# A change to a kernel

A Trainium2 kernel in raw Bass. Each change is traced through the code before it is run; then its result is given, and at the end why.

## The inputs

From the reference program:

~~~python
kernel_name = 'mk_cond_seq_d1_seqx_r4_5a38b0'
_drawn_inputs = setup_inputs
def setup_inputs(seed: int=0):
    np.random.seed(seed)
    _w = jnp.asarray
    def _rec_inputs():
        import jax
        import jax.numpy as jnp
        _rk = jax.random.key(seed)
        x = -0.0003929 + 0.9999 * jax.random.normal(jax.random.fold_in(_rk, 1), (16, 256, 256), jnp.float32)
        _lenS = 256 - jax.random.randint(jax.random.fold_in(_rk, 7), (16,), 0, max(1, 256 // 4) + 1, jnp.int32)
        _lenS2 = 256 - jax.random.randint(jax.random.fold_in(_rk, 8), (16,), 0, max(1, 256 // 4) + 1, jnp.int32)
        cond_256 = -0.0209273 + 1.04763 * jax.random.normal(jax.random.fold_in(_rk, 11), (16, 64), jnp.float32)
        return (x, cond_256)
    x, cond_256 = _rec_inputs()
    def _L0_cond_setup():
        import jax, jax.numpy as jnp
        import numpy as np
        EPS = 1e-06
        def act_quant(x):
            scale = 127.0 / jnp.clip(jnp.max(jnp.abs(x), axis=-1, keepdims=True), 1e-05, None)
            return jnp.clip(jnp.round(x * scale), -128.0, 127.0) / scale
        def weight_quant(w):
            scale = 1.0 / jnp.clip(jnp.mean(jnp.abs(w)), 1e-05, None)
            return jnp.clip(jnp.round(w * scale), -1.0, 1.0) / scale
        key = jax.random.key(seed)
        k0, k1, k2, k3, k4 = jax.random.split(key, 5)
        B, S, D, FF, C = (4, 1024, 256, 1024, 64)
        return {'x': jax.random.normal(k0, (B, S, D), jnp.float32), 'cond': jax.random.normal(k1, (B, C), jnp.float32), 'norm_w': jax.random.normal(k2, (D, C), jnp.float32) * 0.02, 'up_w': jax.random.normal(k3, (2 * FF, D), jnp.float32) * 0.02, 'down_w': jax.random.normal(k4, (D, FF), jnp.float32) * 0.02}
    _L0_cond_all = _L0_cond_setup()
    _L0_cond_in = {k: v for k, v in _L0_cond_all.items() if k in ('norm_w', 'up_w', 'down_w')}
    del _L0_cond_all
    return {'x': x, 'cond_256': cond_256, 'L0_cond_norm_w': _L0_cond_in['norm_w'], 'L0_cond_up_w': _L0_cond_in['up_w'], 'L0_cond_down_w': _L0_cond_in['down_w']}
def setup_inputs(seed=0):
    import zlib
    import numpy as np
    out = dict(_drawn_inputs(seed))
    spreads = {}
    factors = {'cond_256': 8.0, 'L0_cond_norm_w': 8.0}
    for name, (base, spread) in spreads.items():
        noise = np.random.default_rng([zlib.crc32(name.encode()), seed]).standard_normal(out[name].shape)
        drawn = base * np.exp(spread * noise) if base else spread * noise
        out[name] = jnp.asarray(drawn.astype(out[name].dtype))
    for name, factor in factors.items():
        out[name] = (out[name] * factor).astype(out[name].dtype)
    return out
~~~

## The kernel

This version passes the check below.

~~~python
from contextlib import ExitStack
import concourse.bass as bass
from concourse import mybir
P = 128
F32 = mybir.dt.float32
F32R = mybir.dt.float32r
BF16 = mybir.dt.bfloat16
FP16 = mybir.dt.float16
I32 = mybir.dt.int32
ALU = mybir.AluOpType
ACT = mybir.ActivationFunctionType
AX = mybir.AxisListType
EPS = 1e-6
CLIP = 1e-5
QMAX = 127.0
ROUND = 1.5 * 2.0 ** 23
FP16_BIAS = 1536.0
ROUND_FP16 = ROUND + 0x6600
WARM_UP = 9
RSQRT_SEED = float(0x5F3759DF)
RSQRT_STEPS = 3
def gated_ffn(nc, x_rows, x_cols, cond_norm_t, up_t, down_t, out_rows):
    bodies, _, K, body_tokens = x_cols.shape
    batches, _, per_batch, D = x_rows.shape
    C = cond_norm_t.shape[0]
    UP_BLOCKS, BLOCK = up_t.shape[1], up_t.shape[3]
    HALVES = UP_BLOCKS // 2
    FF = HALVES * BLOCK
    FCH = FF // P
    TILES = body_tokens // P
    ROWS = TILES // per_batch
    TOK = per_batch * P
    assert K * P == D and FCH * P == FF and bodies * ROWS == batches
    with ExitStack() as ctx:
        def sb(name, shape, dt):
            return ctx.enter_context(nc.sbuf_tensor(name, shape, dt))
        def psum(name, shape, dt):
            return ctx.enter_context(nc.psum_tensor(name, shape, dt))
        def sem(name):
            return ctx.enter_context(nc.semaphore(name))
        x_sb = sb("x_sb", [P, batches, per_batch, D], F32)
        xt_sb = sb("xt_sb", [P, bodies, K, body_tokens], F32)
        up_sb = sb("up_sb", [P, UP_BLOCKS, K, BLOCK], F32)
        down_sb = sb("down_sb", [P, FCH, D], F32)
        cond_norm_sb = sb("cond_norm_sb", [C, batches + D], F32)
        cond_sb = cond_norm_sb[:, 0:batches]
        norm_sb = cond_norm_sb[:, batches:batches + D].rearrange("c (k p) -> c k p", k=K)
        up_hi = sb("up_hi", [P, UP_BLOCKS, K, BLOCK], F32R)
        up_lo = sb("up_lo", [P, UP_BLOCKS, K, BLOCK], F32R)
        xs_hi = sb("xs_hi", [P, ROWS, K, TOK], F32R)
        xs_lo = sb("xs_lo", [P, ROWS, K, TOK], F32R)
        down_round = sb("down_round", [P, FCH, D], F32)
        down_abs = sb("down_abs", [P, FCH, D], F32)
        down_q = sb("down_q", [P, FCH, D], BF16)
        h_q = sb("h_q", [P, 2, FCH, P], BF16)
        gelu = sb("gelu", [P, HALVES, BLOCK], F32)
        h = sb("h", [P, 2, FF + 1], F32)
        h_round = sb("h_round", [P, 2, FF], F32)
        h_int = sb("h_int", [P, 2, FF], BF16)
        scale_sb = sb("scale_sb", [P, K, batches], F32)
        ones = sb("ones", [P, P], F32)
        round_bias = sb("round_bias", [P, 1], F32)
        last_round_bias = sb("last_round_bias", [P, 1], F32)
        ident = sb("ident", [P, P], FP16)
        warm = sb("warm", [P, BLOCK], BF16)
        square = sb("square", [P, TILES, D], F32)
        sumsq = sb("sumsq", [P, TILES], F32)
        ms = sb("ms", [P, TILES], F32)
        rs = sb("rs", [P, TILES], F32)
        rs_quant = sb("rs_quant", [P, TILES], F32)
        rs_next = sb("rs_next", [P, TILES], F32)
        newton = sb("newton", [P, TILES], F32)
        absmax = sb("absmax", [P, 1], F32)
        rowmax = sb("rowmax", [P, 2], F32)
        inverse = sb("inverse", [P, 1], F32)
        quant = sb("quant", [P, 2], F32)
        dequant = sb("dequant", [P, 2], F32)
        down_sum = sb("down_sum", [P, 1], F32)
        down_mean = sb("down_mean", [P, 1], F32)
        down_scale = sb("down_scale", [P, 1], F32)
        down_factor = sb("down_factor", [P, 1], F32)
        gate_ps = [psum(f"gate_ps{c}", [P, BLOCK], F32) for c in range(HALVES)]
        val_ps = [psum(f"val_ps{c}", [P, BLOCK], F32) for c in range(HALVES)]
        last_turn_ps = [ps[:, :].bitcast(FP16) for ps in gate_ps]
        setup_ps = psum("setup_ps", [P, 512], F32)
        y_ps = [psum(f"y_ps{n}", [P, 512], F32) for n in range(2)]
        cond_loaded = sem("cond_loaded")
        up_loaded = [[sem(f"up_loaded{n}{k}") for k in range(K)] for n in range(UP_BLOCKS)]
        down_loaded = sem("down_loaded")
        xt_first_loaded = sem("xt_first_loaded")
        x_first_loaded = sem("x_first_loaded")
        xt_loaded = sem("xt_loaded")
        x_loaded = sem("x_loaded")
        stored = sem("stored")
        sp_passed = sem("sp_passed")
        pool_passed = sem("pool_passed")
        ones_ready = sem("ones_ready")
        bias_ready = sem("bias_ready")
        warm_ready = sem("warm_ready")
        ident_zero = sem("ident_zero")
        ident_ready = sem("ident_ready")
        scale_ps_ready = sem("scale_ps_ready")
        scale_ready = sem("scale_ready")
        up_hi_ready = sem("up_hi_ready")
        up_lo_ready = sem("up_lo_ready")
        down_sum_ready = sem("down_sum_ready")
        down_sum_ps_ready = sem("down_sum_ps_ready")
        down_step = sem("down_step")
        down_scale_ready = sem("down_scale_ready")
        down_round_ready = sem("down_round_ready")
        down_clip_ready = sem("down_clip_ready")
        down_q_ready = sem("down_q_ready")
        sumsq_ready = sem("sumsq_ready")
        newton_step = sem("newton_step")
        ms_ready = sem("ms_ready")
        rs_ready = sem("rs_ready")
        xs_hi_ready = sem("xs_hi_ready")
        xs_ready = sem("xs_ready")
        gate_ready = sem("gate_ready")
        val_ready = sem("val_ready")
        gelu_ready = sem("gelu_ready")
        h_ready = sem("h_ready")
        absmax_ready = sem("absmax_ready")
        rowmax_ready = sem("rowmax_ready")
        inverse_ready = sem("inverse_ready")
        quant_ready = sem("quant_ready")
        dequant_ready = sem("dequant_ready")
        round_ready = sem("round_ready")
        h_int_ready = sem("h_int_ready")
        turned = [sem(f"turned{n}") for n in range(2)]
        y_ready = sem("y_ready")
        y_done = sem("y_done")
        last_rounded = [sem(f"last_rounded{c}") for c in range(HALVES)]
        last_turned = [sem(f"last_turned{c}") for c in range(HALVES)]
        last_h_q_ready = [sem(f"last_h_q_ready{c}") for c in range(HALVES)]
        block = ctx.enter_context(nc.Block())
        def wait_alone(engine, semaphore, value, passed):
            engine.wait_ge(semaphore, value)
            engine.sem_inc(passed, 1)
        def of_slot(i, j):
            return i * (TILES // 2) + j // 2
        def before(i, j):
            return (i, j - 1) if j >= 1 else (i - 1, j - 1 + TILES)
        def two_before(i, j):
            return before(*before(i, j))
        @block.sync
        def _(sp):
            def load_body(i):
                sp.wait_ge(xt_loaded, 16 * i)
                sp.wait_ge(x_loaded, 16 * i)
                sp.dma_start(x_sb[:, bass.ds(i * ROWS, ROWS), :, :],
                             x_rows[bass.ds(i * ROWS, ROWS)].rearrange("b p j d -> p b j d"))\
                    .then_inc(x_loaded, 16)
                sp.dma_start(xt_sb[:, bass.ds(i, 1), :, :].rearrange("p o k t -> p (o k t)"),
                             x_cols[bass.ds(i, 1)].rearrange("o p k t -> p (o k t)"))\
                    .then_inc(xt_loaded, 16)
            def store_row(b):
                sp.wait_ge(y_done, (b + 1) * per_batch)
                sp.dma_start(out_rows[bass.ds(b, 1)].rearrange("o p j d -> (o p) (j d)"),
                             x_sb[:, bass.ds(b, 1), :, :].rearrange("p o j d -> p (o j d)")).then_inc(stored, 16)
            def turn(t, slot, reused):
                if reused:
                    wait_alone(sp, y_ready, t - 1, sp_passed)
                wait_alone(sp, h_int_ready, t + 1, sp_passed)
                sp.dma_start_transpose(h_q[:, slot, :, :], h_int[:, slot, :]).then_inc(turned[slot], 16)
            def body(i, first, load, last):
                for j in range(TILES):
                    if not (last and j == TILES - 1):
                        turn(i * TILES + j, j % 2, not (first and j < 2))
                    if j % per_batch == 1 and not (first and j == 1):
                        store_row(i * ROWS + j // per_batch - 1)
                    if load and j == 1:
                        load_body(i + 2)
            sp.dma_start(cond_norm_sb[:, :], cond_norm_t).then_inc(cond_loaded, 16)
            sp.dma_start(xt_sb[:, 0, :, 0:TOK], x_cols[0, :, :, 0:TOK]).then_inc(xt_first_loaded, 16)
            sp.dma_start(x_sb[:, 0, :, :], x_rows[0]).then_inc(x_first_loaded, 16)
            for n in range(UP_BLOCKS):
                for k in range(K):
                    sp.dma_start(up_sb[:, n, k, :], up_t[:, n, k, :]).then_inc(up_loaded[n][k], 16)
            sp.dma_start(down_sb[:, :, :], down_t).then_inc(down_loaded, 16)
            sp.dma_start(xt_sb[:, 0, :, TOK:body_tokens], x_cols[0, :, :, TOK:body_tokens]).then_inc(xt_loaded, 16)
            sp.dma_start(x_sb[:, 1, :, :], x_rows[1]).then_inc(x_loaded, 16)
            load_body(1)
            body(0, True, True, False)
            with sp.Fori(1, bodies - 2) as i:
                body(i, False, True, False)
            body(bodies - 2, False, False, False)
            body(bodies - 1, False, False, True)
            for j in range(per_batch):
                sp.wait_ge(y_done, (batches - 1) * per_batch + j + 1)
                sp.dma_start(out_rows[batches - 1, :, j, :], x_sb[:, batches - 1, j, :]).then_inc(stored, 16)
            sp.wait_ge(stored, 16 * (batches - 1 + per_batch))
        @block.gpsimd
        def _(pool):
            def rsqrt(chain, tiles):
                v, y, w = ms[:, tiles], rs_next[:, tiles], newton[:, tiles]
                steps = 1 + 4 * RSQRT_STEPS
                nc.gpsimd.tensor_scalar(v, sumsq[:, tiles], 1.0 / D, EPS, ALU.mult, ALU.add).then_inc(ms_ready, 1)
                pool_wait(ms_ready, chain + 1)
                nc.gpsimd.tensor_scalar(y.bitcast(I32), v.bitcast(I32), -0.5, RSQRT_SEED, ALU.mult, ALU.add)\
                    .then_inc(newton_step, 1)
                for n in range(RSQRT_STEPS):
                    at = chain * steps + 4 * n
                    pool_wait(newton_step, at + 1)
                    nc.gpsimd.tensor_tensor(w, y, y, ALU.mult).then_inc(newton_step, 1)
                    pool_wait(newton_step, at + 2)
                    nc.gpsimd.tensor_tensor(w, w, v, ALU.mult).then_inc(newton_step, 1)
                    pool_wait(newton_step, at + 3)
                    nc.gpsimd.tensor_scalar(w, w, -0.5, 1.5, ALU.mult, ALU.add).then_inc(newton_step, 1)
                    pool_wait(newton_step, at + 4)
                    nc.gpsimd.tensor_tensor(y, w, y, ALU.mult).then_inc(newton_step, 1)
                pool_wait(newton_step, (chain + 1) * steps)
            def use_rs(tiles):
                nc.gpsimd.tensor_scalar(rs_quant[:, tiles], rs_next[:, tiles], QMAX, None, ALU.mult)\
                    .then_inc(rs_ready, 1)
                nc.gpsimd.tensor_copy(rs[:, tiles], rs_next[:, tiles]).then_inc(rs_ready, 1)
            def pool_wait(semaphore, value):
                wait_alone(pool, semaphore, value, pool_passed)
            nc.gpsimd.memset(round_bias[:, :], ROUND).then_inc(bias_ready, 1)
            nc.gpsimd.memset(last_round_bias[:, :], ROUND_FP16).then_inc(bias_ready, 1)
            nc.gpsimd.memset(warm[:, :], 0.0).then_inc(warm_ready, 1)
            nc.gpsimd.memset(ones[:, :], 1.0).then_inc(ones_ready, 1)
            nc.gpsimd.memset(ident[:, :], 0.0).then_inc(ident_zero, 1)
            pool.wait_ge(ident_zero, 1)
            nc.gpsimd.affine_select(out=ident[:, :], in_=ident[:, :], compare_op=ALU.not_equal, fill=1.0,
                                    base=0, pattern=[[-1, P]], channel_multiplier=1).then_inc(ident_ready, 1)
            early, late = slice(0, TILES // 2), slice(TILES // 2, TILES)
            pool.wait_ge(sumsq_ready, TILES // 2)
            rsqrt(0, early)
            use_rs(early)
            pool.wait_ge(down_loaded, 16)
            pool.wait_ge(down_scale_ready, 1)
            nc.gpsimd.tensor_scalar(down_round[:, :, :], down_sb[:, :, :], down_scale[:, :], ROUND,
                                    ALU.mult, ALU.add).then_inc(down_round_ready, 1)
            pool.wait_ge(sumsq_ready, TILES)
            rsqrt(1, late)
            use_rs(late)
            with pool.Fori(1, bodies) as i:
                pool_wait(sumsq_ready, (i + 1) * TILES)
                rsqrt(i + 1, slice(0, TILES))
                pool_wait(quant_ready, i * TILES - TILES // 2)
                use_rs(early)
                pool_wait(quant_ready, i * TILES)
                use_rs(late)
        @block.tensor
        def _(pe):
            def parts(b_slot, j):
                tokens = slice((j % per_batch) * P, (j % per_batch + 1) * P)
                for k in range(K):
                    yield k, xs_hi[:, b_slot, k, tokens], up_hi
                    yield k, xs_hi[:, b_slot, k, tokens], up_lo
                    yield k, xs_lo[:, b_slot, k, tokens], up_hi
            def up_product(out, j, n, done, wait_parts):
                every = list(parts(j // per_batch, j))
                for m, (k, x_part, up_part) in enumerate(every):
                    if wait_parts and m % (len(every) // K) == 0:
                        pe.wait_ge(up_lo_ready, n * K + k + 1)
                    mm = nc.tensor.matmul(out[:, :], x_part, up_part[:, n, k, :],
                                          start=(m == 0), stop=(m == len(every) - 1))
                mm.then_inc(done, 1)
            def gate_half(i, j, c, first):
                t = i * TILES + j
                if not (first and j == 0):
                    pe.wait_ge(gelu_ready, HALVES * (t - 1) + c + 1)
                up_product(gate_ps[c], j, 2 * c, gate_ready, first and j == 0)
            def val_half(i, j, c, first):
                t = i * TILES + j
                if not (first and j == 0):
                    pe.wait_ge(h_ready, HALVES * (t - 1) + c + 1)
                up_product(val_ps[c], j, 2 * c + 1, val_ready, first and j == 0)
            def down_product(i, j, reused):
                t, slot = i * TILES + j, j % 2
                pe.wait_ge(turned[slot], 16 * (of_slot(i, j) + 1))
                if reused:
                    pe.wait_ge(y_done, t - 1)
                for n in range(FCH):
                    mm = nc.tensor.matmul(y_ps[slot][:, 0:D], h_q[:, slot, n, :], down_q[:, n, :],
                                          start=(n == 0), stop=(n == FCH - 1))
                mm.then_inc(y_ready, 1)
            def body(i, first):
                for j in range(TILES):
                    t = i * TILES + j
                    if j % per_batch == 0:
                        pe.wait_ge(xs_ready, i * ROWS + j // per_batch + 1)
                    gate_half(i, j, 0, first)
                    val_half(i, j, 0, first)
                    if first and j == 1:
                        pe.wait_ge(ones_ready, 1)
                        pe.wait_ge(down_sum_ready, 1)
                        nc.tensor.matmul(setup_ps[:, 0:1], ones[:, :], down_sum[:, :], start=True, stop=True)\
                            .then_inc(down_sum_ps_ready, 1)
                    gate_half(i, j, 1, first)
                    if not (first and j < 2):
                        if first and j == 2:
                            pe.wait_ge(down_q_ready, 1)
                        down_product(*two_before(i, j), not (first and j < 4))
                    val_half(i, j, 1, first)
            pe.wait_ge(cond_loaded, 16)
            for k in range(K):
                mm = nc.tensor.matmul(setup_ps[:, k * batches:(k + 1) * batches], norm_sb[:, k, :], cond_sb,
                                      start=True, stop=True)
            mm.then_inc(scale_ps_ready, 1)
            pe.wait_ge(warm_ready, 1)
            for n in range(WARM_UP):
                nc.tensor.matmul(y_ps[0][:, :], warm[:, 0:P], warm[:, :], start=True, stop=True)
            body(0, True)
            with pe.Fori(1, bodies) as i:
                body(i, False)
            down_product(bodies - 1, TILES - 2, True)
            pe.wait_ge(ident_ready, 1)
            slot = (TILES - 1) % 2
            low = h_round[:, slot, :].bitcast(FP16).rearrange("p (f two) -> p f two", two=2)[:, :, 0]
            half = FCH // HALVES
            for c in range(HALVES):
                pe.wait_ge(last_rounded[c], 1)
                for n in range(half):
                    f = c * half + n
                    mm = nc.tensor.transpose(last_turn_ps[c][:, n * P:(n + 1) * P], low[:, f * P:(f + 1) * P],
                                             ident[:, :])
                mm.then_inc(last_turned[c], 1)
            pe.wait_ge(y_done, bodies * TILES - 2)
            for c in range(HALVES):
                pe.wait_ge(last_h_q_ready[c], 1)
                for n in range(half):
                    f = c * half + n
                    mm = nc.tensor.matmul(y_ps[slot][:, 0:D], h_q[:, slot, f, :], down_q[:, f, :],
                                          start=(f == 0), stop=(f == FCH - 1))
            mm.then_inc(y_ready, 1)
        @block.scalar
        def _(act):
            def sum_of_squares(i, j):
                row = x_sb[:, bass.ds(i * ROWS + j // per_batch, 1), j % per_batch, :]\
                    .rearrange("p o d -> p (o d)")
                nc.scalar.activation(square[:, j, :], row, ACT.Square,
                                     accum_out=sumsq[:, j:j + 1]).then_inc(sumsq_ready, 1)
            def gelu_half(i, j, c, first):
                t = i * TILES + j
                act.wait_ge(gate_ready, HALVES * t + c + 1)
                if c == 0 and j in (0, TILES // 2):
                    act.wait_ge(rs_ready, 4 * i + (2 if j == 0 else 4))
                if not (first and j == 0):
                    act.wait_ge(h_ready, HALVES * (t - 1) + c + 1)
                nc.scalar.activation(gelu[:, c, :], gate_ps[c][:, :], ACT.Gelu,
                                     scale=rs[:, j:j + 1]).then_inc(gelu_ready, 1)
            def round_rows(t, slot, reused):
                act.wait_ge(quant_ready, t + 1)
                if reused:
                    act.wait_ge(h_int_ready, t - 1)
                nc.scalar.activation(h_round[:, slot, :], h[:, slot, 0:FF], ACT.Identity,
                                     scale=quant[:, slot:slot + 1], bias=round_bias[:, :])\
                    .then_inc(round_ready, 1)
            def body(i, first, last):
                for j in range(TILES):
                    t = i * TILES + j
                    if j == 2 and not last:
                        act.wait_ge(x_loaded, 16 * (i + 2))
                        act.wait_ge(ms_ready, i + 2)
                    gelu_half(i, j, 0, first)
                    if not (first and j == 0):
                        round_rows(t - 1, (j - 1) % 2, not (first and j < 3))
                    if j == 2 and not last:
                        for n in range(TILES):
                            sum_of_squares(i + 1, n)
                    if first and j == 1:
                        act.wait_ge(x_loaded, 16)
                        for n in range(TILES // 2, TILES):
                            sum_of_squares(i, n)
                    gelu_half(i, j, 1, first)
                    if first and j == 0:
                        act.wait_ge(down_loaded, 16)
                        nc.scalar.activation(down_abs[:, :, :], down_sb[:, :, :], ACT.Abs,
                                             accum_out=down_sum[:, :]).then_inc(down_sum_ready, 1)
                    if first and j == 1:
                        act.wait_ge(down_clip_ready, 1)
                        nc.scalar.activation(down_q[:, :, :], down_round[:, :, :], ACT.Copy, bias=-ROUND)\
                            .then_inc(down_q_ready, 1)
            act.wait_ge(bias_ready, 1)
            nc.scalar.activation(gelu[:, 0, 0:1], round_bias[:, :], ACT.Gelu)
            act.wait_ge(x_first_loaded, 16)
            for j in range(TILES // 2):
                sum_of_squares(0, j)
            for n in range(UP_BLOCKS):
                for k in range(K):
                    act.wait_ge(up_loaded[n][k], 16)
                    nc.scalar.activation(up_hi[:, n, k, :], up_sb[:, n, k, :], ACT.Copy).then_inc(up_hi_ready, 1)
            body(0, True, False)
            with act.Fori(1, bodies - 1) as i:
                body(i, False, False)
            body(bodies - 1, False, True)
            last = bodies * TILES - 1
            slot = last % 2
            act.wait_ge(quant_ready, last + 1)
            act.wait_ge(h_int_ready, last - 1)
            nc.scalar.activation(h_round[:, slot, 0:BLOCK], h[:, slot, 0:BLOCK], ACT.Identity,
                                 scale=quant[:, slot:slot + 1], bias=last_round_bias[:, :])\
                .then_inc(last_rounded[0], 1)
            act.wait_ge(last_turned[0], 1)
            act.wait_ge(y_ready, last - 1)
            nc.scalar.activation(h_q[:, slot, 0:FCH // HALVES, :].rearrange("p n t -> p (n t)"),
                                 last_turn_ps[0][:, 0:BLOCK], ACT.Copy, bias=-FP16_BIAS)\
                .then_inc(last_h_q_ready[0], 1)
        @block.vector
        def _(dve):
            def scaled_parts(i, row, reused):
                b = i * ROWS + row
                if reused:
                    dve.wait_ge(xt_loaded, 16 * (i + 1))
                if reused:
                    dve.wait_ge(val_ready, (b - ROWS + 1) * per_batch * HALVES)
                tokens = slice(row * TOK, (row + 1) * TOK)
                for k in range(K):
                    xt = xt_sb[:, bass.ds(i, 1), k, tokens].rearrange("p o t -> p (o t)")
                    nc.vector.tensor_scalar(xs_hi[:, row, k, :], xt, scale_sb[:, k, bass.ds(b, 1)], None, ALU.mult)\
                        .then_inc(xs_hi_ready, 1)
                for k in range(K):
                    xt = xt_sb[:, bass.ds(i, 1), k, tokens].rearrange("p o t -> p (o t)")
                    dve.wait_ge(xs_hi_ready, b * K + k + 1)
                    ins = nc.vector.scalar_tensor_tensor(xs_lo[:, row, k, :], xt, scale_sb[:, k, bass.ds(b, 1)],
                                                         xs_hi[:, row, k, :].bitcast(F32), ALU.mult, ALU.subtract)
                ins.then_inc(xs_ready, 1)
            def h_half(i, j, c, first):
                t = i * TILES + j
                slot = j % 2
                columns = slice(c * BLOCK, (c + 1) * BLOCK)
                dve.wait_ge(val_ready, HALVES * t + c + 1)
                dve.wait_ge(gelu_ready, HALVES * t + c + 1)
                if c == 0 and not (first and j < 2):
                    dve.wait_ge(round_ready, t - 1)
                nc.vector.tensor_tensor(h[:, slot, columns], val_ps[c][:, :], gelu[:, c, :], ALU.mult)\
                    .then_inc(h_ready, 1)
                dve.wait_ge(h_ready, HALVES * t + c + 1)
                if c == 0:
                    nc.vector.tensor_reduce(h[:, slot, FF:FF + 1], h[:, slot, columns], AX.X, ALU.max,
                                            apply_absolute_value=True).then_inc(absmax_ready, 1)
                else:
                    dve.wait_ge(absmax_ready, HALVES * t + 1)
                    nc.vector.tensor_reduce(absmax[:, :], h[:, slot, BLOCK:FF + 1], AX.X, ALU.max,
                                            apply_absolute_value=True).then_inc(absmax_ready, 1)
            def row_factors(i, j):
                t = i * TILES + j
                slot = j % 2
                dve.wait_ge(absmax_ready, HALVES * (t + 1))
                nc.vector.tensor_scalar(rowmax[:, slot:slot + 1], absmax[:, :], rs[:, j:j + 1], CLIP, ALU.mult, ALU.max)\
                    .then_inc(rowmax_ready, 1)
                if j in (0, TILES // 2):
                    dve.wait_ge(rs_ready, 4 * i + (2 if j == 0 else 4))
                dve.wait_ge(rowmax_ready, t + 1)
                nc.vector.reciprocal(inverse[:, :], rowmax[:, slot:slot + 1]).then_inc(inverse_ready, 1)
                dve.wait_ge(inverse_ready, t + 1)
                nc.vector.tensor_tensor(quant[:, slot:slot + 1], rs_quant[:, j:j + 1], inverse[:, :], ALU.mult)\
                    .then_inc(quant_ready, 1)
            def row_results(t, slot):
                nc.vector.tensor_scalar(dequant[:, slot:slot + 1], rowmax[:, slot:slot + 1], down_factor[:, :],
                                        None, ALU.mult).then_inc(dequant_ready, 1)
            def integers(i, j, reused):
                t, slot = i * TILES + j, j % 2
                dve.wait_ge(round_ready, t + 1)
                if reused:
                    dve.wait_ge(turned[slot], 16 * of_slot(i, j))
                nc.vector.tensor_scalar(h_int[:, slot, :], h_round[:, slot, :], -ROUND, None, ALU.add)\
                    .then_inc(h_int_ready, 1)
            def result(i, j):
                t = i * TILES + j
                row = x_sb[:, bass.ds(i * ROWS + j // per_batch, 1), j % per_batch, :]\
                    .rearrange("p o d -> p (o d)")
                dve.wait_ge(y_ready, t + 1)
                dve.wait_ge(dequant_ready, t + 1)
                nc.vector.scalar_tensor_tensor(row, y_ps[j % 2][:, 0:D], dequant[:, j % 2:j % 2 + 1], row,
                                               ALU.mult, ALU.add).then_inc(y_done, 1)
            def body(i, first, last):
                for j in range(TILES):
                    t = i * TILES + j
                    h_half(i, j, 0, first)
                    if not (first and j == 0):
                        integers(*before(i, j), not (first and j < 3))
                        row_results(t - 1, (j - 1) % 2)
                    if first and j == 1:
                        dve.wait_ge(down_round_ready, 1)
                        nc.vector.tensor_scalar(down_round[:, :, :], down_round[:, :, :], ROUND + 1.0, ROUND - 1.0,
                                                ALU.min, ALU.max).then_inc(down_clip_ready, 1)
                    if j == 0 and not first:
                        scaled_parts(i, 1, True)
                    if j == per_batch and not last:
                        scaled_parts(i + 1, 0, True)
                    h_half(i, j, 1, first)
                    row_factors(i, j)
                    if last and j == TILES - 1:
                        slot = j % 2
                        dve.wait_ge(quant_ready, bodies * TILES)
                        dve.wait_ge(h_int_ready, bodies * TILES - 2)
                        nc.vector.tensor_scalar(h_round[:, slot, BLOCK:FF], h[:, slot, BLOCK:FF],
                                                quant[:, slot:slot + 1], ROUND_FP16, ALU.mult, ALU.add)\
                            .then_inc(last_rounded[1], 1)
                    if first and j == 0:
                        down_weights_scale()
                        dve.wait_ge(xt_loaded, 16)
                        scaled_parts(i, 1, False)
                    if not (first and j < 2):
                        result(*two_before(i, j))
            def down_weights_scale():
                dve.wait_ge(down_sum_ps_ready, 1)
                nc.vector.tensor_scalar(down_mean[:, :], setup_ps[:, 0:1], 1.0 / (FF * D), CLIP, ALU.mult, ALU.max)\
                    .then_inc(down_step, 1)
                dve.wait_ge(down_step, 1)
                nc.vector.reciprocal(down_scale[:, :], down_mean[:, :]).then_inc(down_scale_ready, 1)
                nc.vector.tensor_scalar(down_factor[:, :], down_mean[:, :], 1.0 / QMAX, None, ALU.mult)\
                    .then_inc(down_step, 1)
                dve.wait_ge(down_step, 2)
            dve.wait_ge(scale_ps_ready, 1)
            nc.vector.tensor_scalar(scale_sb[:, :, :].rearrange("p k b -> p (k b)"), setup_ps[:, 0:K * batches],
                                    1.0, None, ALU.add).then_inc(scale_ready, 1)
            dve.wait_ge(scale_ready, 1)
            dve.wait_ge(xt_first_loaded, 16)
            scaled_parts(0, 0, False)
            for n in range(UP_BLOCKS):
                for k in range(K):
                    dve.wait_ge(up_hi_ready, n * K + k + 1)
                    nc.vector.tensor_tensor(up_lo[:, n, k, :], up_sb[:, n, k, :], up_hi[:, n, k, :].bitcast(F32),
                                            ALU.subtract).then_inc(up_lo_ready, 1)
            body(0, True, False)
            with dve.Fori(1, bodies - 1) as i:
                body(i, False, False)
            body(bodies - 1, False, True)
            last = bodies * TILES - 1
            dve.wait_ge(y_done, last - 1)
            row_results(last, last % 2)
            result(bodies - 1, TILES - 2)
            dve.wait_ge(last_turned[1], 1)
            dve.wait_ge(y_ready, last - 1)
            nc.vector.tensor_scalar(h_q[:, last % 2, FCH // HALVES:FCH, :].rearrange("p n t -> p (n t)"),
                                    last_turn_ps[1][:, 0:BLOCK], -FP16_BIAS, None, ALU.add)\
                .then_inc(last_h_q_ready[1], 1)
            result(bodies - 1, TILES - 1)
def kernel(x, cond_256, L0_cond_norm_w, L0_cond_up_w, L0_cond_down_w):
    import numpy as np
    import concourse.bacc as bacc
    from concourse.bass_utils import run_bass_kernel_spmd
    x, cond, norm_w, up_w, down_w = (np.asarray(a) for a in (x, cond_256, L0_cond_norm_w, L0_cond_up_w,
                                                             L0_cond_down_w))
    batches, seq, d = x.shape
    ff = down_w.shape[1]
    per_batch, k, half, body_rows = seq // P, d // P, ff // 2, 2
    x_rows = x.reshape(batches, P, per_batch, d)
    x_cols = x_rows.reshape(batches // body_rows, body_rows, P, per_batch, k, P).transpose(0, 5, 4, 1, 3, 2)
    x_cols = x_cols.reshape(batches // body_rows, P, k, body_rows * seq)
    up_t = up_w.reshape(2, 2, half, k, P)[::-1].transpose(4, 1, 0, 3, 2).reshape(P, 4, k, half)
    down_t = down_w.reshape(d, ff // P, P).transpose(2, 1, 0)
    cond_norm_t = np.concatenate([cond.T, norm_w.T], axis=1)
    arrays = {"x_rows": x_rows, "x_cols": x_cols, "cond_norm_t": cond_norm_t, "up_t": up_t, "down_t": down_t}
    arrays = {name: np.ascontiguousarray(a) for name, a in arrays.items()}
    nc = bacc.Bacc("TRN2", target_bir_lowering=False, num_devices=1)
    args = [nc.dram_tensor(name, a.shape, mybir.dt.from_np(a.dtype), kind="ExternalInput").ap()
            for name, a in arrays.items()]
    out = nc.dram_tensor("y_rows", x_rows.shape, F32, kind="ExternalOutput").ap()
    gated_ffn(nc, *args, out)
    r = run_bass_kernel_spmd(nc, [arrays], core_ids=[0])
    return r.results[0]["y_rows"].reshape(batches, seq, d)
~~~

## The check

Each version is built for the chip and then run in the instruction-level simulator with its race detector on. The run must end, and the outputs must be finite and agree with the reference within bounds. A version can fail by a data race, a semaphore race, a deadlock, NaN or inf, wrong values, a read of memory that it has not written, or a refusal by the build. The simulator fills memory that was never written with NaN and refuses most reads of bytes that still belong to an earlier tile. The race detector takes semaphore waits and drains, with what follows from them, as order. Queue order serves between TensorE's matmuls and transposes, except in the row-tile case below; on another engine it does not order a compute instruction's write after an earlier compute instruction's read, whatever the distance. It also counts as data races, when nothing orders them, two engines on one PSUM bank and 32-partition quadrant, reads included; two matmuls from different row tiles of one tiling mode into one bank and quadrant; and two Pool instructions in which different Q7 cores both read or both write the same 16 partitions, the cores being counted from each operand's start partition. A wait on an engine's compute instruction covers its earlier compute instructions. Most reads of SBUF or PSUM bytes last written under another tensor's name are refused, padding included.

## Change 1, to the kernel above

~~~diff
--- before.py
+++ after.py
@@ -54,7 +54,7 @@
         down_q = sb("down_q", [P, FCH, D], BF16)
         h_q = sb("h_q", [P, 2, FCH, P], BF16)
         gelu = sb("gelu", [P, HALVES, BLOCK], F32)
-        h = sb("h", [P, 2, FF + 1], F32)
+        h = sb("h", [P, 2, FF + 2], F32)
         h_round = sb("h_round", [P, 2, FF], F32)
         h_int = sb("h_int", [P, 2, FF], BF16)
         scale_sb = sb("scale_sb", [P, K, batches], F32)
@@ -79,6 +79,7 @@
         down_mean = sb("down_mean", [P, 1], F32)
         down_scale = sb("down_scale", [P, 1], F32)
         down_factor = sb("down_factor", [P, 1], F32)
+        LAST_PARTS = [slice(0, BLOCK // 2), slice(BLOCK // 2, BLOCK)]
         gate_ps = [psum(f"gate_ps{c}", [P, BLOCK], F32) for c in range(HALVES)]
         val_ps = [psum(f"val_ps{c}", [P, BLOCK], F32) for c in range(HALVES)]
         last_turn_ps = [ps[:, :].bitcast(FP16) for ps in gate_ps]
@@ -130,6 +131,8 @@
         turned = [sem(f"turned{n}") for n in range(2)]
         y_ready = sem("y_ready")
         y_done = sem("y_done")
+        last_val_ready = sem("last_val_ready")
+        last_h_ready = sem("last_h_ready")
         last_rounded = [sem(f"last_rounded{c}") for c in range(HALVES)]
         last_turned = [sem(f"last_turned{c}") for c in range(HALVES)]
         last_h_q_ready = [sem(f"last_h_q_ready{c}") for c in range(HALVES)]
@@ -250,24 +253,29 @@
                     yield k, xs_hi[:, b_slot, k, tokens], up_hi
                     yield k, xs_hi[:, b_slot, k, tokens], up_lo
                     yield k, xs_lo[:, b_slot, k, tokens], up_hi
-            def up_product(out, j, n, done, wait_parts):
+            def up_product(out, j, n, columns, done, wait_parts):
                 every = list(parts(j // per_batch, j))
                 for m, (k, x_part, up_part) in enumerate(every):
                     if wait_parts and m % (len(every) // K) == 0:
                         pe.wait_ge(up_lo_ready, n * K + k + 1)
-                    mm = nc.tensor.matmul(out[:, :], x_part, up_part[:, n, k, :],
+                    mm = nc.tensor.matmul(out[:, columns], x_part, up_part[:, n, k, columns],
                                           start=(m == 0), stop=(m == len(every) - 1))
                 mm.then_inc(done, 1)
             def gate_half(i, j, c, first):
                 t = i * TILES + j
                 if not (first and j == 0):
                     pe.wait_ge(gelu_ready, HALVES * (t - 1) + c + 1)
-                up_product(gate_ps[c], j, 2 * c, gate_ready, first and j == 0)
+                up_product(gate_ps[c], j, 2 * c, slice(0, BLOCK), gate_ready, first and j == 0)
             def val_half(i, j, c, first):
                 t = i * TILES + j
                 if not (first and j == 0):
                     pe.wait_ge(h_ready, HALVES * (t - 1) + c + 1)
-                up_product(val_ps[c], j, 2 * c + 1, val_ready, first and j == 0)
+                up_product(val_ps[c], j, 2 * c + 1, slice(0, BLOCK), val_ready, first and j == 0)
+            def last_val_half():
+                c = HALVES - 1
+                pe.wait_ge(h_ready, HALVES * (bodies * TILES - 1))
+                for part in LAST_PARTS:
+                    up_product(val_ps[c], TILES - 1, 2 * c + 1, part, last_val_ready, False)
             def down_product(i, j, reused):
                 t, slot = i * TILES + j, j % 2
                 pe.wait_ge(turned[slot], 16 * (of_slot(i, j) + 1))
@@ -277,9 +285,8 @@
                     mm = nc.tensor.matmul(y_ps[slot][:, 0:D], h_q[:, slot, n, :], down_q[:, n, :],
                                           start=(n == 0), stop=(n == FCH - 1))
                 mm.then_inc(y_ready, 1)
-            def body(i, first):
+            def body(i, first, last):
                 for j in range(TILES):
-                    t = i * TILES + j
                     if j % per_batch == 0:
                         pe.wait_ge(xs_ready, i * ROWS + j // per_batch + 1)
                     gate_half(i, j, 0, first)
@@ -290,11 +297,16 @@
                         nc.tensor.matmul(setup_ps[:, 0:1], ones[:, :], down_sum[:, :], start=True, stop=True)\
                             .then_inc(down_sum_ps_ready, 1)
                     gate_half(i, j, 1, first)
-                    if not (first and j < 2):
-                        if first and j == 2:
+                    if not first:
+                        down_product(*two_before(i, j), True)
+                    if last and j == TILES - 1:
+                        last_val_half()
+                    else:
+                        val_half(i, j, 1, first)
+                    if first and j >= 2:
+                        if j == 2:
                             pe.wait_ge(down_q_ready, 1)
-                        down_product(*two_before(i, j), not (first and j < 4))
-                    val_half(i, j, 1, first)
+                        down_product(0, j - 2, False)
             pe.wait_ge(cond_loaded, 16)
             for k in range(K):
                 mm = nc.tensor.matmul(setup_ps[:, k * batches:(k + 1) * batches], norm_sb[:, k, :], cond_sb,
@@ -303,15 +315,16 @@
             pe.wait_ge(warm_ready, 1)
             for n in range(WARM_UP):
                 nc.tensor.matmul(y_ps[0][:, :], warm[:, 0:P], warm[:, :], start=True, stop=True)
-            body(0, True)
-            with pe.Fori(1, bodies) as i:
-                body(i, False)
+            body(0, True, False)
+            with pe.Fori(1, bodies - 1) as i:
+                body(i, False, False)
+            body(bodies - 1, False, True)
             down_product(bodies - 1, TILES - 2, True)
             pe.wait_ge(ident_ready, 1)
             slot = (TILES - 1) % 2
             low = h_round[:, slot, :].bitcast(FP16).rearrange("p (f two) -> p f two", two=2)[:, :, 0]
             half = FCH // HALVES
-            for c in range(HALVES):
+            for c in (1, 0):
                 pe.wait_ge(last_rounded[c], 1)
                 for n in range(half):
                     f = c * half + n
@@ -319,12 +332,12 @@
                                              ident[:, :])
                 mm.then_inc(last_turned[c], 1)
             pe.wait_ge(y_done, bodies * TILES - 2)
-            for c in range(HALVES):
+            for c in (1, 0):
                 pe.wait_ge(last_h_q_ready[c], 1)
                 for n in range(half):
                     f = c * half + n
                     mm = nc.tensor.matmul(y_ps[slot][:, 0:D], h_q[:, slot, f, :], down_q[:, f, :],
-                                          start=(f == 0), stop=(f == FCH - 1))
+                                          start=(f == half), stop=(f == half - 1))
             mm.then_inc(y_ready, 1)
         @block.scalar
         def _(act):
@@ -436,6 +449,23 @@
                     dve.wait_ge(absmax_ready, HALVES * t + 1)
                     nc.vector.tensor_reduce(absmax[:, :], h[:, slot, BLOCK:FF + 1], AX.X, ALU.max,
                                             apply_absolute_value=True).then_inc(absmax_ready, 1)
+            def last_h_half():
+                slot = (TILES - 1) % 2
+                t = bodies * TILES - 1
+                dve.wait_ge(gelu_ready, HALVES * (t + 1))
+                for n, part in enumerate(LAST_PARTS):
+                    columns = slice(BLOCK + part.start, BLOCK + part.stop)
+                    dve.wait_ge(last_val_ready, n + 1)
+                    nc.vector.tensor_tensor(h[:, slot, columns], val_ps[1][:, part], gelu[:, 1, part], ALU.mult)\
+                        .then_inc(last_h_ready, 1)
+                    dve.wait_ge(last_h_ready, 2 * n + 1)
+                    if n == 0:
+                        nc.vector.tensor_reduce(h[:, slot, FF + 1:FF + 2], h[:, slot, columns], AX.X, ALU.max,
+                                                apply_absolute_value=True).then_inc(last_h_ready, 1)
+                    else:
+                        dve.wait_ge(absmax_ready, HALVES * t + 1)
+                        nc.vector.tensor_reduce(absmax[:, :], h[:, slot, columns.start:FF + 2], AX.X, ALU.max,
+                                                apply_absolute_value=True).then_inc(absmax_ready, 1)
             def row_factors(i, j):
                 t = i * TILES + j
                 slot = j % 2
@@ -482,7 +512,10 @@
                         scaled_parts(i, 1, True)
                     if j == per_batch and not last:
                         scaled_parts(i + 1, 0, True)
-                    h_half(i, j, 1, first)
+                    if last and j == TILES - 1:
+                        last_h_half()
+                    else:
+                        h_half(i, j, 1, first)
                     row_factors(i, j)
                     if last and j == TILES - 1:
                         slot = j % 2
@@ -524,12 +557,12 @@
             last = bodies * TILES - 1
             dve.wait_ge(y_done, last - 1)
             row_results(last, last % 2)
-            result(bodies - 1, TILES - 2)
             dve.wait_ge(last_turned[1], 1)
             dve.wait_ge(y_ready, last - 1)
             nc.vector.tensor_scalar(h_q[:, last % 2, FCH // HALVES:FCH, :].rearrange("p n t -> p (n t)"),
                                     last_turn_ps[1][:, 0:BLOCK], -FP16_BIAS, None, ALU.add)\
                 .then_inc(last_h_q_ready[1], 1)
+            result(bodies - 1, TILES - 2)
             result(bodies - 1, TILES - 1)
 def kernel(x, cond_256, L0_cond_norm_w, L0_cond_up_w, L0_cond_down_w):
     import numpy as np
~~~

### Trace

1. The diff hunk by hunk.
 - `h` grows from FF+1 to FF+2 columns per slot.
 - `LAST_PARTS` splits BLOCK into two slices.
 - Semaphores `last_val_ready` and `last_h_ready` are added.
 - `up_product` takes `columns`; `gate_half` and `val_half` pass the full slice; `last_val_half` writes `val_ps[1]` in two parts.
 - PE `body` gains `last`; the first body's `down_product` moves after `val_half`; the last body calls `last_val_half`.
 - PE's Fori ends at `bodies - 1`, with the last body written out.
 - Final transposes and down matmuls run c = 1, then 0, with start/stop moved.
 - DVE gains `last_h_half`, called in the last body at the last tile.
 - `result(bodies - 1, TILES - 2)` moves after the DVE write of `h_q`.

2. Sizes. x is (16, 256, 256), so per_batch = 2, K = 2 and body_tokens = 512. Then TILES = 4, ROWS = 2, bodies = 8. `up_t` is [128, 4, 2, 512], so BLOCK = 512, HALVES = 2, FF = 1024, FCH = 8. The last tile is t = 31, slot 1. `LAST_PARTS` is 0:256 and 256:512. Each `val_ps[c]` is 512 fp32, 2048 bytes, which is one whole PSUM bank. The 8 bytes added to `h` do not matter for space.

3. First body on PE. Could moving `down_product` after `val_half` block? At j = 2 PE finishes val c = 1 of t = 2, waits `down_q_ready` 1, then `turned[0]` 16. `down_q` is written by ACT at its j = 1, and turn(0) needs `h_int_ready` 1, incremented by DVE at its j = 1. Neither depends on PE past t = 2. DVE's `result(0)` at j = 2 waits `y_ready` 1, which then arrives. At j = 3, `down_product(0, 1, False)` waits `turned[1]` 16, from `h_int_ready` 2 at DVE's j = 2. The False flag is what `not (first and j < 4)` gave for j = 2, 3. No cycle appears.

4. Middle trip, i = 1, j = 0: `two_before` is (0, 2), t = 2, slot 0. PE waits `turned[0]` for 16*(0*2+1+1) = 32 and `y_done` >= 1. SP's turn(2) needs `y_ready` 1 and `h_int_ready` 3, both reached in the first body. The removed `t` in PE's `body` had no reader. Closed.

5. Last body counts. `last_val_half` waits `h_ready` >= 2*31 = 62, the same number that `val_half` would use, 2*30+2. That covers the DVE read of `val_ps[1]` at t = 30. `val_ready` now ends at 63. Does anything wait for 64? `h_half` c = 0 at t = 31 waits 63, and `scaled_parts` in the last body runs only row 1 at j = 0. Its wait is (15-2+1)*2*2 = 56. Nothing wants 64.

6. `last_val_half` against `last_h_half`. PE runs:
`for part in LAST_PARTS: up_product(val_ps[c], TILES - 1, 2 * c + 1, part, last_val_ready, False)`.
Part 0 issues 6 matmuls into `val_ps[1][:, 0:256]`, the sixth carrying `then_inc(last_val_ready, 1)`. Part 1 follows at once: with `wait_parts` False, `up_product` has no wait, so 6 more matmuls write `val_ps[1][:, 256:512]`.
DVE waits `gelu_ready` 64, then `last_val_ready` >= 1 for n = 0, and issues
`nc.vector.tensor_tensor(h[:, slot, columns], val_ps[1][:, part], gelu[:, 1, part], ALU.mult)`, reading columns 0:256.

7. Is the DVE read of part 0 ordered with PE's writes of part 1? The read is released at `last_val_ready` 1, which is the completion of part 0 only. PE has no wait on `last_h_ready` anywhere; its only waiters are on DVE. The earlier wait on `gelu_ready` concerns ACT reading `gate_ps[1]`, and ACT waits on `gate_ready` 64, which PE increments before `last_val_half`. So no chain puts part 1 before the read, nor the read before part 1.

8. Does it matter that the columns are disjoint? Both halves lie in one 2 KiB bank, all 128 partitions, all four quadrants. The Trainium skill's PSUM page states that TensorE writes and VectorE reads on the same bank and quadrant collide even at disjoint columns and that the hardware does not arbitrate. The check counts two engines on one bank and quadrant as a data race. In time, DVE starts just as PE streams the second six matmuls, unless it is still held by earlier work; either way the order is missing.

9. Accumulation of part 1: its first matmul has start=True and, by the same skill page, clears bits over the bank but not data. Part 0 is complete by then, so its sums stand. No fault there.

10. `last_h_half` sums. `last_h_ready` goes 1 (product 0), 2 (reduce 0), 3 (product 1). For n = 1 DVE waits 2*1+1 = 3, so queue order aside, reduce 0's write of column FF+1 is covered as an earlier instruction. The final reduce reads columns 768:1026, including FF (c = 0 maximum, covered by `absmax_ready` 63) and FF+1. `absmax_ready` becomes 64, what `row_factors` waits for. Every byte read is written under `h` first.

11. Tail. `last_rounded[1]` is incremented by DVE after `row_factors`, `last_rounded[0]` by ACT; PE takes 1 then 0. DVE waits `last_turned[1]` and `y_ready` 30, so h_q slot 1 is free of t = 29. PE's `y_done` wait is 30, already given at the last body's j = 3, so moving result(30) later does not block. Matmuls run f = 4..7, 0..3, starting at f = 4 and stopping at f = 3. `result(30)` reads `y_ps[0]`, a different bank from `y_ps[1]`. Transposes of c = 0 write `gate_ps[0]` while DVE reads `gate_ps[1]`, different banks again.

12. Weighing. The counts, the tail reorder and the maxima hold. The remaining fault is the unordered pair on the bank of `val_ps[1]`: PE's part 1 matmuls against DVE's part 0 read, missing an order on every schedule. The forecast is a report of a data race through a PSUM bank conflict.

Verdict before the run: it fails with a data race (chance of passing: 4 in 100).

### Result

The version failed with a data race.

~~~text
PsumBankConflict: PSUM bank conflict (core 0): DVE READ(val_ps1) and the earlier PE WRITE(val_ps1) both use PSUM bank 3, partitions 0-31, and nothing orders them: the earlier instruction is PE instruction #1026 and engine DVE is only synchronized with PE instructions through #1020.
Prior Instruction I-973 :  PE Matmult out=[dt.float32@val_ps1_set+256:[[512, 128], [1, 256]]] in=[dt.float32r@up_hi_set+3840:[[4096, 128], [1, 256]], dt.float32r@xs_lo_set+896:[[1024, 128], [1, 128]]] start_tensor_calc=False stop_tensor_calc=True tile_size=(128, 128) tile_position=(0, 0)  update:S[last_val_ready]++1
Current Instruction I-1769 : DVE TensorTensor wait:S[last_val_ready]>=1 out=[dt.float32@h_set+1538:[[2052, 128], [1, 256]]] in=[dt.float32@val_ps1_set:[[512, 128], [1, 256]], dt.float32@gelu_set+512:[[1024, 128], [1, 256]]] op=AluOpType.mult  update:S[last_h_ready]++1
~~~

## Trying a fix

Step 7 found this fault. DVE's `val_ps1` read, waiting `last_val_ready` 1, knows PE through #1020, part 0's sixth matmul; PE's #1026 is part 1's sixth, at offset 256 of bank 3. Part 1 needs another bank: `setup_ps` is idle by then.

~~~diff
--- before.py
+++ after.py
@@ -85,4 +85,5 @@
         last_turn_ps = [ps[:, :].bitcast(FP16) for ps in gate_ps]
         setup_ps = psum("setup_ps", [P, 512], F32)
+        last_val_ps = [val_ps[HALVES - 1], setup_ps]
         y_ps = [psum(f"y_ps{n}", [P, 512], F32) for n in range(2)]
         cond_loaded = sem("cond_loaded")
@@ -275,6 +276,6 @@
                 c = HALVES - 1
                 pe.wait_ge(h_ready, HALVES * (bodies * TILES - 1))
-                for part in LAST_PARTS:
-                    up_product(val_ps[c], TILES - 1, 2 * c + 1, part, last_val_ready, False)
+                for out, part in zip(last_val_ps, LAST_PARTS):
+                    up_product(out, TILES - 1, 2 * c + 1, part, last_val_ready, False)
             def down_product(i, j, reused):
                 t, slot = i * TILES + j, j % 2
@@ -457,5 +458,5 @@
                     columns = slice(BLOCK + part.start, BLOCK + part.stop)
                     dve.wait_ge(last_val_ready, n + 1)
-                    nc.vector.tensor_tensor(h[:, slot, columns], val_ps[1][:, part], gelu[:, 1, part], ALU.mult)\
+                    nc.vector.tensor_tensor(h[:, slot, columns], last_val_ps[n][:, part], gelu[:, 1, part], ALU.mult)\
                         .then_inc(last_h_ready, 1)
                     dve.wait_ge(last_h_ready, 2 * n + 1)
~~~

Part 1 now goes to `setup_ps`, so DVE's read of part 0 shares no bank with it, and part 1's read waits `last_val_ready` 2. Reusing `setup_ps` is the new risk: its last DVE reader, `down_mean`, ran in the first body, before the `h_ready` 62 that PE waits for. Its 512 columns hold 256:512, and no space or count changes. A fault hidden in the reordered tail remains possible, though its waits recount cleanly. Chance of passing: 91 in 100.

The patched version passed the check.

The run bears out that moving part 1 to `setup_ps` removes the race, and that no fault behind it is reported; the patched version was not run on a chip. The patch cures the fault and adds no wait, so PE may still compute part 1 while DVE reads part 0. It takes up a bank idle by then. A PE wait on `last_h_ready` 1 before part 1 would also give order, but would lose that overlap.

## Why change 1 failed

The deciding rule is the PSUM skill page's, repeated in the check: two engines on one bank and 32-partition quadrant need an order, even at disjoint columns. Before the change, `val_ready` rose only after the whole bank was written, and PE's wait on `h_ready` kept the next tile's writes behind DVE's read.

A run on a chip could give wrong results: the page measures such overlap as PSUM_COLLISION with mostly wrong data for the reader. Whether these two overlap in time on a chip was not run.

The trace in hindsight. Steps 6 to 8 decided it, and they hold. The result settles step 8's question of whether disjoint columns are reported. The recounted values stand: 62 for `h_ready`, 63 as the last `val_ready`, 56 for `scaled_parts`, 64 for `absmax_ready`, 30 for the tail's `y_done` and `y_ready`. The tail reorder of step 11 stays in the patched version, which passed the check.

To carry over. When one PSUM tile's product is split so that another engine can start on the first part, check whether both parts share a bank and quadrant; if they do, the two engines' accesses need an order, since disjoint columns do not separate them.
